# A change to a kernel

A Trainium2 kernel in raw Bass. Each change is traced through the code before it is run; then its result is given, and at the end why.

## The kernel

This version passes the check below. Parts that the changes do not touch are left out, as marked.

~~~python
import math
from contextlib import ExitStack
import concourse.bass as bass
from concourse import mybir
P = 128
ALU = mybir.AluOpType
ACT = mybir.ActivationFunctionType
AX = mybir.AxisListType
F32 = mybir.dt.float32
BF16 = mybir.dt.bfloat16
U8 = mybir.dt.uint8
I32 = mybir.dt.int32
LN_EPS = 1e-5
NORM_EPS = 1e-12
BALL_EPS = 1e-7
SLOPE = 0.2
MASKED = -9e15
def gnn_stack(nc, x_d, adj_d, Qw, Qb, Kw, Kb, Vw, Vb, a_rel, Pw, Pb, w_k, w_q, W2, a2, out_d):
    N, D = x_d.shape
    NT = N // P
    H = a_rel.shape[2]
    DM = Qw.shape[1]
    DC = DM // P
    REL = 2
    E = w_k.shape[1]
    HALF = 512
    TW = 2 * HALF
    NB = N // TW
    PARTS = 3
    DA = D + 1
    DX = D + 2
    RING = 16
    BLOCKS = N // HALF
    PER_HEAD = BLOCKS * NT
    PAIR = 2 * PER_HEAD
    SLOTS = 4
    NQ = 2 * REL * H
    ctx = ExitStack()
    with ctx:
        def sb(name, shape, dt=F32):
            return ctx.enter_context(nc.sbuf_tensor(name, shape, dt))
        big = sb("big", [P, NT * N])
        mask = sb("mask", [P, NT, N], U8)
        x = sb("x_nat", [P, NT, D])
        h = sb("h_nat", [P, NT, DX])
        hT = sb("hT", [P, N])
        work = sb("work", [P, NT, D])
        ident = sb("ident", [P, P])
        identb = sb("identb", [P, P], BF16)
        onesf = sb("onesf", [P, P])
        stat = sb("stat", [P, 8, NT])
        small = sb("small", [P, 64])
        op_l = sb("op_l", [P, 2, N], BF16)
        op_r = sb("op_r", [P, 2, N], BF16)
        wall = sb("wall", [DA, NQ])
        arel = sb("arel", [P, REL, 2 * DC, H])
        pb = sb("pb", [P, D])
        wkq = sb("wkq", [D, 2 * E])
# ... lines 59 to 63 left out
        def part(n, shape=None):
            v = big[:, at[0]:at[0] + n]
            at[0] += n
            return v
# ... lines 68 to 74 left out
        vp = part(NT * H * DA).rearrange("p (h t d) -> p h t d", h=H, t=NT)
        s_nat = part(NQ * NT).rearrange("p (q t) -> p q t", q=NQ)
        s_rem = part(NQ * NT).rearrange("p (q t) -> p q t", q=NQ)
        split = part(NQ * PARTS * NT // 2).bitcast(BF16).rearrange("p (q c t) -> p q c t", q=NQ, c=PARTS)
        splitT = part(NQ * PARTS * NT // 2).bitcast(BF16)
        m_nat = part(REL * H * NT).rearrange("p (q t) -> p q t", q=REL * H)
        m_tmp = part(REL * H * NT).rearrange("p (q t) -> p q t", q=REL * H)
        mT = part(P)
        wload = part(3 * DM).rearrange("p (w n) -> p w n", w=3)[0:DA, :, :]
        wT = part(3 * DC * DA).rearrange("p (w c n) -> p w c n", w=3, c=DC)
        pw = part(DC * D).rearrange("p (c n) -> p c n", c=DC)
        assert at[0] <= H * N
        adjb = ring.rearrange("p r n -> p (r n)").bitcast(BF16).rearrange("p (r n) -> p r n", n=N)
        NADJ = RING * HALF * 2 // N
        eT = big[:, :].rearrange("p (t n) -> p t n", t=NT)
        kqT = op_l[:, :, :].rearrange("p b n -> p (b n)").bitcast(F32)
        qT = op_r[:, :, :].rearrange("p b n -> p (b n)").bitcast(F32)
        y = sb("y_nat", [P, NT, D])
        yT = hT
        at[0] = 0
        lhs3 = part(N)
        rden = part(N)
        rdis = part(N)
        g3 = part(2 * NT * DX).rearrange("p (v t d) -> p v t d", v=2, t=NT)
        NW = 5
# ... lines 100 to 106 left out
        ps = ctx.enter_context(nc.psum_tensor("ps", [P, 8, HALF], F32))
        psb = ps[:, :, :].rearrange("p b n -> p (b n)").bitcast(BF16).rearrange("p (b n) -> p b n", b=8)
        split_d = nc.dram_tensor("split_scratch", [NQ, PARTS, N], BF16, kind="Internal").ap()
        split2_d = nc.dram_tensor("split2_scratch", [4, PARTS, N], BF16, kind="Internal").ap()
        m_d = nc.dram_tensor("max_scratch", [H, N], F32, kind="Internal").ap()
        m2_d = nc.dram_tensor("max2_scratch", [1, N], F32, kind="Internal").ap()
        vp_d = nc.dram_tensor("value_scratch", [H, P, NT * DA], F32, kind="Internal").ap()
# ... lines 114 to 123 left out
        s = {n: ctx.enter_context(nc.semaphore(n)) for n in names}
        adj_in = [ctx.enter_context(nc.semaphore(f"adj_in{n}")) for n in range(NADJ)]
        staged = [s["staged0"], s["staged1"]]
        STAGED = 16 * (4 * 2 + 2)
        def bc(v, n=D):
            return v.unsqueeze(2).to_broadcast([P, NT, n])
        def row_group(op, b, g, r0, n):
            return op[32 * g + r0:32 * g + r0 + n, b, :]
        block = ctx.enter_context(nc.Block())
        @block.sync
        def _(sp):
            def stage(b, sq, s2q, m_row, v_src):
                for g in range(4):
                    sp.dma_start(row_group(op_l, b, g, 0, PARTS), s2q(g // 2)).then_inc(staged[b], 16)
                    sp.dma_start(row_group(op_r, b, g, PARTS, PARTS), sq(g // 2)).then_inc(staged[b], 16)
                sp.dma_start(mrow[:, b, :], m_row.to_broadcast([P, N])).then_inc(staged[b], 16)
                sp.dma_start(vst[:, b, :, :].rearrange("p t d -> p (t d)"), v_src).then_inc(staged[b], 16)
# ... lines 141 to 152 left out
            with nc.allow_non_contiguous_dma(reason="128 values"):
                sp.dma_start(a12[:, :], a2.rearrange("(c p) o -> p (c o)", c=2)).then_inc(s["l12_in"], 16)
            sp.wait_ge(s["split_copied"], 1)
            for c in range(NQ * PARTS * NT // P):
                sp.dma_start(split_d.rearrange("q c (t n) -> (q c t) n", n=P)[c * P:(c + 1) * P, :],
                             splitT[:, c * P:(c + 1) * P]).then_inc(s["rows_out"], 16)
            sp.wait_ge(s["m_copied"], 1)
            sp.dma_start(m_d.rearrange("h (t n) -> (h t) n", n=P), mT[:, :]).then_inc(s["m_out"], 16)
            sp.wait_ge(s["vp_ones"], 1)
            sp.wait_ge(s["vp_read"], NT)
            sp.dma_start(vp_d.rearrange("h p n -> p h n"), vp.rearrange("p h t d -> p h (t d)"))\
                .then_inc(s["vp_out"], 16)
            sp.wait_ge(s["rows_out"], 16 * (NQ * PARTS * NT // P))
            sp.wait_ge(s["m_out"], 16)
            sp.wait_ge(s["vp_out"], 16)
            sp.wait_ge(s["ones"], 3)
            def stage_head(b, head):
                stage(b, lambda r: split_d[bass.ds(head + r * H, 1), :, :].rearrange("o c n -> (o c) n"),
                      lambda r: split_d[bass.ds(head + (REL + r) * H, 1), :, :].rearrange("o c n -> (o c) n"),
                      m_d[bass.ds(head, 1), :], vp_d[bass.ds(head, 1), :, :].rearrange("o p n -> (o p) n"))
            stage_head(0, 0)
            stage_head(1, 1)
            with sp.Fori(1, H // 2) as i:
                for b in range(2):
                    sp.wait_ge(s["acc_free"], i * (2 * BLOCKS) + (b - 1) * BLOCKS)
                    stage_head(b, i * 2 + b)
            sp.wait_ge(s["split_copied"], 2)
            sp.dma_start(split2_d.rearrange("q c (t n) -> (q c t) n", n=P)[0:96, :], splitT[0:96, 0:P])\
                .then_inc(s["rows_out"], 16)
            sp.dma_start(split2_d.rearrange("q c (t n) -> (q c t) n", n=P)[96:192, :], splitT[0:96, P:2 * P])\
                .then_inc(s["rows_out"], 16)
            sp.wait_ge(s["m_copied"], 2)
            sp.dma_start(m2_d.rearrange("h (t n) -> (h t) n", n=P), mT[0:NT, :]).then_inc(s["m_out"], 16)
# ... lines 186 to 188 left out
            for g in range(4):
                sp.dma_start(row_group(op_l, 0, g, 0, PARTS), split2_d[2 + g // 2, :, :]).then_inc(s["ops2"], 16)
                sp.dma_start(row_group(op_r, 0, g, PARTS, PARTS), split2_d[g // 2, :, :]).then_inc(s["ops2"], 16)
            sp.dma_start(mrow[:, 0, :], m2_d[0:1, :].to_broadcast([P, N])).then_inc(s["ops2"], 16)
            sp.wait_ge(s["x_ready"], 4)
            sp.dma_start(out_d.rearrange("(t p) d -> p t d", p=P), x[:, :, :]).then_inc(s["out_done"], 16)
            sp.wait_ge(s["out_done"], 16)
        TILES0 = H * PER_HEAD
        LAG_W, LAG_P = 5, 7
        @block.gpsimd
        def _(pool):
            for t in range(NADJ):
                pool.dma_start(adjb[:, t, :], adj_d[t * P:(t + 1) * P, :]).then_inc(adj_in[t], 16)
            pool.memset(ident[:, :], 0.0).then_inc(s["ids"], 1)
            pool.memset(identb[:, :], 0.0).then_inc(s["ids"], 1)
            pool.wait_ge(s["ids"], 2)
            for m in (ident, identb):
                pool.affine_select(out=m[:, :], in_=m[:, :], compare_op=ALU.not_equal, fill=1.0, base=0,
                                   pattern=[[-1, P]], channel_multiplier=1).then_inc(s["ids2"], 1)
            pool.memset(op_l[:, :, :], 1.0).then_inc(s["ones"], 1)
            pool.memset(op_r[:, :, :], 1.0).then_inc(s["ones"], 1)
            pool.memset(onesf[:, :], 1.0).then_inc(s["ones"], 1)
            for t in range(NADJ, NT):
                pool.wait_ge(s["adj_turned"], 2 * (t - NADJ) + 2)
                pool.dma_start(adjb[:, t % NADJ, :], adj_d[t * P:(t + 1) * P, :])\
                    .then_inc(adj_in[t % NADJ], 16)
            def shift(k, kk, b):
                i0 = kk // NT % BLOCKS * HALF
                pool.wait_ge(s["leaked"], k + 1)
                pool.tensor_tensor(ring[:, kk % RING, :], ring[:, kk % RING, :], mrow[:, b, i0:i0 + HALF],
                                   ALU.subtract).then_inc(s["shifted"], 1)
            with pool.Fori(0, H // 2) as i:
                for kk in range(PAIR):
                    shift(i * PAIR + kk, kk, kk // PER_HEAD)
            pool.wait_ge(s["big_bias"], 1)
            pool.wait_ge(s["e_products"], NB * NT)
            pool.memset(op_l[:, :, :], 1.0).then_inc(s["ones"], 1)
            pool.memset(op_r[:, :, :], 1.0).then_inc(s["ones"], 1)
            for kk in range(PER_HEAD):
                shift(TILES0 + kk, kk, 0)
            for k in range(NB * NT + 1):
                if k < NB * NT:
                    u = k % NW
                    pool.wait_ge(s["logs"], 2 * k + 2)
                    pool.tensor_tensor(wB[:, u, :], wB[:, u, :], wA[:, u, :], ALU.subtract).then_inc(s["ratio"], 1)
                if k >= 1:
                    u = (k - 1) % NW
                    pool.wait_ge(s["l2"], k)
                    pool.tensor_tensor(wD[:, u, :], wD[:, u, :], wC[:, u, :], ALU.subtract).then_inc(s["art"], 1)
        @block.vector
        def _(dve):
            chain = [0]
            def link(ins):
                chain[0] += 1
                ins.then_inc(s["dve_chain"], 1)
                dve.wait_ge(s["dve_chain"], chain[0])
            def ts(out, in_, s1, s2, o0, o1=None):
                if o1 is None:
                    return dve.tensor_scalar(out, in_, s1, None, o0)
                return dve.tensor_scalar(out, in_, s1, s2, o0, o1)
            def tt(out, a, b, op):
                return dve.tensor_tensor(out, a, b, op)
            roots = [0]
            def root(dst, var):
                ts(stat[:, 4, :], var, 1.0, None, ALU.mult).then_inc(s["ln_var"], 1)
                roots[0] += 1
                dve.wait_ge(s["ln_std"], roots[0])
                link(dve.reciprocal(stat[:, 6, :], stat[:, 5, :]))
                link(tt(stat[:, 6, :], stat[:, 6, :], var, ALU.mult))
                link(tt(stat[:, 6, :], stat[:, 6, :], stat[:, 5, :], ALU.add))
                link(ts(stat[:, 6, :], stat[:, 6, :], 0.5, None, ALU.mult))
                link(dve.reciprocal(dst, stat[:, 6, :]))
            def center(v):
                link(dve.reduce_sum(stat[:, 0, :], v, AX.X))
                link(ts(stat[:, 0, :], stat[:, 0, :], 1.0 / D, None, ALU.mult))
                link(tt(work[:, :, :], v, bc(stat[:, 0, :]), ALU.subtract))
            def sum_squares(dst, v, scratch):
                link(tt(scratch, v, v, ALU.mult))
                link(dve.reduce_sum(dst, scratch, AX.X))
            def layer_norm(last=True):
                center(x[:, :, :])
                sum_squares(stat[:, 1, :], work[:, :, :], h[:, :, 0:D])
                link(ts(stat[:, 1, :], stat[:, 1, :], 1.0 / D, LN_EPS, ALU.mult, ALU.add))
                root(stat[:, 2, :], stat[:, 1, :])
                link(tt(work[:, :, :], work[:, :, :], bc(stat[:, 2, :]), ALU.mult))
                r = ts(h[:, :, 0:D], work[:, :, :], 0.0, None, ALU.max)
                if last:
                    r.then_inc(s["h_ready"], 1)
                else:
                    link(r)
            def split3(src, rem, dst):
                link(dve.tensor_copy(dst[:, :, 0, :], src))
                link(tt(rem, src, dst[:, :, 0, :], ALU.subtract))
                link(dve.tensor_copy(dst[:, :, 1, :], rem))
                link(tt(rem, rem, dst[:, :, 1, :], ALU.subtract))
                dve.tensor_copy(dst[:, :, 2, :], rem).then_inc(s["split_ready"], 1)
            def copy_h(n, rows):
                dve.wait_ge(s["h_turned"], n)
                dve.tensor_copy(hT[0:rows, 0:N // 2], ps[0:rows, 0:2, :].rearrange("p b n -> p (b n)"))\
                    .then_inc(s["hT_ready"], 1)
# ... lines 289 to 298 left out
            dve.tensor_copy(wall[:, :], ps[0:DA, 7, 0:NQ]).then_inc(s["wall_ready"], 1)
# ... lines 300 to 307 left out
            RH = REL * H
# ... lines 309 to 316 left out
            link(tt(m_nat, m_nat, m_tmp, ALU.max))
            tt(m_tmp[:, 0:H, :], m_nat[:, 0:H, :], m_nat[:, H:RH, :], ALU.max).then_inc(s["m_ready"], 1)
            dve.wait_ge(s["split_turned"], 1)
            dve.tensor_copy(splitT[:, :], psb[:, 0:2, 0:NQ * PARTS * NT // 2].rearrange("p b n -> p b n"))\
                .then_inc(s["split_copied"], 1)
            dve.wait_ge(s["m_turned"], 1)
            dve.tensor_copy(mT[:, :], ps[:, 7, 0:P]).then_inc(s["m_copied"], 1)
            HB = NT // 2
            for t in range(NT):
                dve.wait_ge(s["adj_turned"], 2 * t + 1)
                dve.tensor_copy(mask[:, 0:HB, t * P:(t + 1) * P],
                                psb[:, 0 + 2 * (t % 2), :].rearrange("p (j n) -> p j n", n=P)).then_inc(s["adj_copied"], 1)
            def select(k, kk):
                jt, i0 = kk % NT, kk // NT % BLOCKS * HALF
                dve.wait_ge(s["scores"], k + 1)
                dve.sem_inc(s["scores_seen"], 1)
                dve.copy_predicated(ps[:, kk % SLOTS, :], mask[:, jt, i0:i0 + HALF], ps[:, 4 + kk % 2, :])\
                    .then_inc(s["selected"], 1)
            def leak(k, kk):
                r = ring[:, kk % RING, :]
                dve.wait_ge(s["relus"], k + 1)
                dve.scalar_tensor_tensor(r, ps[:, kk % SLOTS, :], SLOPE, r, ALU.mult, ALU.add)\
                    .then_inc(s["leaked"], 1)
            def take_sums(k, kk, head):
                blk = kk // NT
                dve.wait_ge(s["products"], k + 1)
                dst = outT[0:DA, bass.ds(head, 1), :] if not isinstance(head, int) else outT[0:DA, head:head + 1, :]
                i0 = blk % BLOCKS * HALF
                dve.tensor_copy(dst.rearrange("p o n -> p (o n)")[:, i0:i0 + HALF], ps[0:DA, 6 + blk % 2, :])\
                    .then_inc(s["acc_free"], 1)
            def tiles(base, n, head0, carried, drain):
                for kk in range(n + (LAG_P + 2 if drain else 0)):
                    if kk < n:
                        select(base + kk, kk)
                    if (kk >= 1 or carried) and kk - 1 < n:
                        leak(base + kk - 1, kk - 1)
                    e = kk - LAG_P - 1
                    if e % NT == NT - 1 and (e >= 0 or carried) and e < n:
                        take_sums(base + e, e, head0 + e // PER_HEAD)
            tiles(0, PAIR, 0, False, False)
            with dve.Fori(1, H // 2) as i:
                tiles(i * PAIR, PAIR, i * 2, True, False)
            tiles(TILES0, 0, H, True, True)
# ... lines 360 to 378 left out
            link(ts(stat[:, 2, :], stat[:, 2, :], 1.0 / NORM_EPS, None, ALU.min))
            tt(h[:, :, 0:D], work[:, :, :], bc(stat[:, 2, :]), ALU.mult).then_inc(s["h_ready"], 1)
            copy_h(2, DA)
            dve.wait_ge(s["kq_done"], 1)
            dve.tensor_copy(kqT[0:E, :], ps[0:E, 0:4, :].rearrange("p b n -> p (b n)")).then_inc(s["kq_ready"], 1)
            dve.wait_ge(s["kqn_done"], 1)
            kq = ps[:, 4, 0:NT * 2 * E]
            v = work[:, :, :].rearrange("p a d -> p (a d)")[:, 0:NT * 2 * E]
            link(dve.tensor_copy(v, kq))
            link(tt(v, v, v, ALU.mult))
            link(dve.reduce_sum(stat[:, 0:2, :].rearrange("p a t -> p (a t)"), v.rearrange("p (m e) -> p m e", e=E), AX.X))
            dve.reduce_max(small[:, 0:2], stat[:, 0:2, :].rearrange("p a t -> p (a t)").rearrange("p (t w) -> p w t", w=2),
                           AX.X).then_inc(s["mx_done"], 1)
            dve.wait_ge(s["big_ready"], 1)
            link(dve.reduce_max(small[0:1, 2:4], ps[0:1, 5, 0:2 * P].rearrange("p (w n) -> p w n", w=2), AX.X))
            tt(small[0:1, 4:5], small[0:1, 2:3], small[0:1, 3:4], ALU.mult).then_inc(s["big_b"], 1)
            dve.wait_ge(s["big_s"], 1)
            ts(small[:, 6:7], ps[:, 5, 2 * P:2 * P + 1], -1.0, None, ALU.mult).then_inc(s["big_bias"], 1)
            for k in range(NB * NT):
                jt, b = k // NB, k % NB
# ... lines 399 to 422 left out
            dve.tensor_copy(w2T[:, :], ps[0:D, 4, 0:D]).then_inc(s["w_copied"], 1)
            dve.wait_ge(s["wa_done"], 2)
            dve.tensor_copy(w2a[:, :], ps[0:D, 5, 0:2]).then_inc(s["wall_ready"], 1)
# ... lines 426 to 445 left out
            dve.tensor_copy(splitT[0:96, 0:2 * P], psb[0:96, 0, 0:2 * P]).then_inc(s["split_copied"], 1)
# ... lines 447 to 469 left out
            LO, HI = 2.0 * math.log(BALL_EPS), 2.0 * math.log(1.0 - 1e-5)
# ... lines 471 to 506 left out
            def dot(dst, a, b):
                link(tt(w3[:, :, :], a, b, ALU.mult))
                link(dve.reduce_sum(dst, w3[:, :, :], AX.X))
# ... lines 510 to 545 left out
        def _(act):
            def root(n):
                act.wait_ge(s["ln_var"], n)
                act.activation(stat[:, 5, :], stat[:, 4, :], ACT.Sqrt).then_inc(s["ln_std"], 1)
            def copy_h(n, rows):
                act.wait_ge(s["h_turned"], n)
                act.activation(hT[0:rows, N // 2:N], ps[0:rows, 2:4, :].rearrange("p b n -> p (b n)"), ACT.Copy)\
                    .then_inc(s["hT_ready"], 1)
            root(1)
            copy_h(1, DA)
            for t in range(NT):
                act.wait_ge(s["vp_done"], t + 1)
                act.activation(vp[:, :, t, 0:D], ps[:, 4 + t % 2, :].rearrange("p (h d) -> p h d", h=H), ACT.Copy)\
                    .then_inc(s["vp_read"], 1)
            HB = NT // 2
            for t in range(NT):
                act.wait_ge(s["adj_turned"], 2 * t + 2)
                act.activation(mask[:, HB:NT, t * P:(t + 1) * P],
                               psb[:, 1 + 2 * (t % 2), :].rearrange("p (j n) -> p j n", n=P), ACT.Copy)\
                    .then_inc(s["adj_copied_b"], 1)
            def tiles(base, n, carried, drain):
                for kk in range(n + (LAG_W if drain else 0)):
                    if kk < n:
                        k = base + kk
                        act.wait_ge(s["selected"], k + 1)
                        if kk >= RING or carried:
                            act.wait_ge(s["products"], k - RING + 1)
                        act.activation(ring[:, kk % RING, :], ps[:, kk % SLOTS, :], ACT.Relu, scale=1.0 - SLOPE)\
                            .then_inc(s["relus"], 1)
                    m = kk - LAG_W
                    if m >= 0 or carried:
                        act.wait_ge(s["shifted"], base + m + 1)
                        act.activation(ring[:, m % RING, :], ring[:, m % RING, :], ACT.Exp).then_inc(s["weights"], 1)
# ... lines 579 to 582 left out
            root(2)
            root(3)
            copy_h(2, DA)
            act.wait_ge(s["kq_t"], 1)
            act.activation(qT[0:E, :], ps[0:E, 4:8, :].rearrange("p b n -> p (b n)"), ACT.Copy).then_inc(s["kq_ready"], 1)
            act.wait_ge(s["big_b"], 1)
            act.activation(small[0:1, 5:6], small[0:1, 4:5], ACT.Sqrt, scale=1.0 / E).then_inc(s["big_b"], 1)
            act.wait_ge(s["big_bias"], 1)
            for k in range(NB * NT):
                jt, b, p2 = k // NB, k % NB, k % 2
# ... lines 593 to 636 left out
        def _(pe):
            def turn(dst_bank, src, rows, sem, n=NT):
                for t in range(n):
                    r = pe.transpose(ps[0:rows, dst_bank + t // 4, t % 4 * P:(t % 4 + 1) * P], src(t), ident[:, :])
                r.then_inc(sem, 1)
# ... lines 642 to 644 left out
                for c in range(DC):
                    r = pe.transpose(ps[:, 4 + n, c * P:c * P + DA], wload[:, n, c * P:(c + 1) * P], ident[0:DA, 0:DA])
            r.then_inc(s["w_turned"], 1)
            pe.wait_ge(s["h_ready"], 1)
            turn(0, lambda t: h[:, t, 0:DA], DA, s["h_turned"])
            pe.wait_ge(s["w_copied"], 1)
            pe.wait_ge(s["a_in"], 16 * 3)
            for n in range(2):
                for r in range(REL):
                    for c in range(DC):
                        o = (n * REL + r) * H
                        m = pe.matmul(ps[0:DA, 7, o:o + H], wT[:, n, c, :], arel[:, r, n * DC + c, :],
                                      start=(c == 0), stop=(c == DC - 1))
            m.then_inc(s["wa_done"], 1)
            for hh in range(H):
                c, p0 = hh // 2, hh % 2 * D
                m = pe.matmul(ps[0:DA, 5 + hh % 2, c * D:(c + 1) * D], wT[p0:p0 + D, 2, c, :], pw[p0:p0 + D, c, :],
                              start=True, stop=True)
            m.then_inc(s["vw_done"], 1)
            pe.wait_ge(s["hT_ready"], 2)
            pe.wait_ge(s["wall_ready"], 1)
            for t in range(NT):
                m = pe.matmul(ps[:, 4, t * NQ:(t + 1) * NQ], hT[0:DA, t * P:(t + 1) * P], wall[:, :], start=True, stop=True)
            m.then_inc(s["s_done"], 1)
            RH = REL * H
            pe.wait_ge(s["mx_done"], 1)
            pe.transpose(ps[0:RH, 7, 0:P], small[:, 0:RH], ident[:, :]).then_inc(s["mx_read"], 1)
            pe.wait_ge(s["mxrow"], 1)
            pe.wait_ge(s["ones"], 3)
            pe.matmul(ps[:, 7, P:P + RH], onesf[0:RH, :], small[0:RH, 24:24 + RH], start=True, stop=True)\
                .then_inc(s["mxb"], 1)
            pe.wait_ge(s["split_ready"], 1)
            flat = split.rearrange("p q c t -> p (q c t)")
            nblk = NQ * PARTS * NT // P
            for c in range(nblk):
                o = c % (nblk // 2) * P
                r = pe.transpose(psb[:, c // (nblk // 2), o:o + P], flat[:, c * P:(c + 1) * P], identb[:, :])
            r.then_inc(s["split_turned"], 1)
            pe.wait_ge(s["m_ready"], 1)
            pe.transpose(ps[:, 7, 0:P], m_tmp[:, 0:H, :].rearrange("p h t -> p (h t)"), ident[:, :]).then_inc(s["m_turned"], 1)
            pe.wait_ge(s["vw_ready"], 1)
            for t in range(NT):
                if t >= 2:
                    pe.wait_ge(s["vp_read"], t - 1)
                pe.matmul(ps[:, 4 + t % 2, :], hT[0:DA, t * P:(t + 1) * P], wload[:, 2, :], start=True, stop=True)\
                    .then_inc(s["vp_done"], 1)
            HB = NT // 2
            pe.wait_ge(s["split_copied"], 1)
            for t in range(NT):
                pe.wait_ge(adj_in[t % NADJ], 16 * (t // NADJ + 1))
                if t >= 2:
                    pe.wait_ge(s["adj_copied"], t - 1)
                    pe.wait_ge(s["adj_copied_b"], t - 1)
                for w in range(2):
                    for j in range(HB):
                        r = pe.transpose(psb[:, w + 2 * (t % 2), j * P:(j + 1) * P],
                                         adjb[:, t % NADJ, (w * HB + j) * P:(w * HB + j + 1) * P], identb[:, :])
                    r.then_inc(s["adj_turned"], 1)
            def score(k, kk, carried):
                jt, i0, b = kk % NT, kk // NT % BLOCKS * HALF, kk // PER_HEAD
                if kk >= SLOTS or carried:
                    pe.wait_ge(s["leaked"], k - SLOTS + 1)
                if kk >= 2 or carried:
                    pe.wait_ge(s["selected"], k - 1)
                for r, bank in ((0, kk % SLOTS), (1, 4 + kk % 2)):
                    p0 = 32 * (2 * r + kk % 2)
                    m = pe.matmul(ps[:, bank, :], op_l[p0:p0 + 2 * PARTS, b, jt * P:(jt + 1) * P],
                                  op_r[p0:p0 + 2 * PARTS, b, i0:i0 + HALF], start=True, stop=True)
                m.then_inc(s["scores"], 1)
            def aggregate(k, kk, acc, carried):
                jt, blk, b = kk % NT, kk // NT, kk // PER_HEAD
                pe.wait_ge(s["weights"], k + 1)
                if jt == 0 and (blk >= 2 or carried):
                    pe.wait_ge(s["acc_free"], acc + blk - 1)
                pe.matmul(ps[0:DA, 6 + blk % 2, :], vst[:, b, jt, :], ring[:, kk % RING, :],
                          start=(jt == 0), stop=(jt == NT - 1)).then_inc(s["products"], 1)
            def tiles(base, n, step, acc, carried, drain):
                for kk in range(n + (LAG_P if drain else 0)):
                    if kk < n:
                        if kk % PER_HEAD == 0 and step is not None:
                            pe.wait_ge(staged[kk // PER_HEAD], (step + 1) * STAGED)
                        score(base + kk, kk, carried)
                    mm = kk - LAG_P
                    if mm >= 0:
                        aggregate(base + mm, mm, acc, carried)
                    elif carried:
                        aggregate(base + mm, mm + PAIR, acc - 2 * BLOCKS, carried)
            pe.wait_ge(s["adj_copied"], NT)
            pe.wait_ge(s["adj_copied_b"], NT)
            pe.wait_ge(s["m_copied"], 1)
            tiles(0, PAIR, 0, 0, False, False)
            with pe.Fori(1, H // 2) as i:
# ... lines 737 to 739 left out
            for t in range(NT):
# ... lines 741 to 745 left out
                r.then_inc(s["out_turned"], 1)
            pe.wait_ge(s["h_ready"], 2)
            turn(0, lambda t: h[:, t, 0:DA], DA, s["h_turned"])
            pe.wait_ge(s["hT_ready"], 4)
            for w, sem in ((1, s["kq_t"]), (0, s["kq_done"])):
                for c in range(4):
                    m = pe.matmul(ps[0:E, 4 * w + c, :], wkq[:, w * E:(w + 1) * E], hT[0:D, c * HALF:(c + 1) * HALF],
                                  start=True, stop=True)
                m.then_inc(sem, 1)
            pe.wait_ge(s["kq_ready"], 2)
            for t in range(NT):
                m = pe.matmul(ps[:, 4, t * 2 * E:(t + 1) * 2 * E], hT[0:D, t * P:(t + 1) * P], wkq[:, :], start=True, stop=True)
            m.then_inc(s["kqn_done"], 1)
            pe.wait_ge(s["mx_done"], 2)
            for w in range(2):
                r = pe.transpose(ps[0:1, 5, w * P:(w + 1) * P], small[:, w:w + 1], ident[:, :])
            r.then_inc(s["big_ready"], 1)
            pe.wait_ge(s["big_b"], 2)
            pe.matmul(ps[:, 5, 2 * P:2 * P + 1], onesf[0:1, :], small[0:1, 5:6], start=True, stop=True).then_inc(s["big_s"], 1)
            pe.wait_ge(s["big_bias"], 1)
            for k in range(NB * NT + 3):
                if k < NB * NT:
                    jt, b, p2 = k // NB, k % NB, k % 2
                    if k >= 2:
                        pe.wait_ge(s["e_exp"], k - 1)
                    for w in range(2):
                        m = pe.matmul(ps[:, 2 * p2 + w, :], qT[0:E, jt * P:(jt + 1) * P],
                                      kqT[0:E, b * TW + w * HALF:b * TW + (w + 1) * HALF], start=True, stop=True)
                    m.then_inc(s["e_scores"], 1)
                if k >= 3:
                    mm = k - 3
# ... lines 777 to 782 left out
            def turn_y(n, rows):
                pe.wait_ge(s["y_read"], 2 * n + 2)
                for t in range(NT):
                    r = pe.transpose(ps[:, t // 4, t % 4 * P:t % 4 * P + rows], yT[0:rows, t * P:(t + 1) * P],
                                     ident[0:rows, 0:rows])
                r.then_inc(s["y_turned"], 1)
# ... lines 789 to 862 left out
_INS = ['x', 'adj', 'L0_gnn_Qw', 'L0_gnn_Qb', 'L0_gnn_Kw', 'L0_gnn_Kb', 'L0_gnn_Vw', 'L0_gnn_Vb', 'L0_gnn_a',
        'L0_gnn_Pw', 'L0_gnn_Pb', 'L1_gnn_w_k', 'L1_gnn_w_q', 'L2_gnn_W', 'L2_gnn_a']
def kernel(**inputs):
# ... lines 866 to 871 left out
    for name in _INS:
        a = _np.ascontiguousarray(inputs[name])
        arrays[f"in_{name}_dram"] = a
        args.append(nc.dram_tensor(f"in_{name}_dram", a.shape, _mybir.dt.from_np(a.dtype), kind="ExternalInput").ap())
    out = nc.dram_tensor("out_dram", inputs["x"].shape, _mybir.dt.float32, kind="ExternalOutput").ap()
# ... lines 877 to 880 left out
~~~

## The check

Each version is built for the chip and then run in the instruction-level simulator with its race detector on. The run must end, and the outputs must be finite and agree with the reference within bounds. A version can fail by a data race, a semaphore race, a deadlock, NaN or inf, wrong values, a read of memory that it has not written, or a refusal by the build. The simulator fills memory that was never written with NaN and refuses most reads of bytes that still belong to an earlier tile.

## Change 1, to the kernel above

~~~diff
--- before.py
+++ after.py
@@ -87,9 +87,16 @@
         adjb = ring.rearrange("p r n -> p (r n)").bitcast(BF16).rearrange("p (r n) -> p r n", n=N)
         NADJ = RING * HALF * 2 // N
         eT = big[:, :].rearrange("p (t n) -> p t n", t=NT)
-        kqT = op_l[:, :, :].rearrange("p b n -> p (b n)").bitcast(F32)
-        qT = op_r[:, :, :].rearrange("p b n -> p (b n)").bitcast(F32)
+        Q_PART, K_PART = (0, 1, 0, 2, 0, 1), (0, 0, 1, 0, 2, 1)
+        ER = len(Q_PART) * E
+        qT, kT = op_l[:, 0, :], op_r[:, 0, :]
         y = sb("y_nat", [P, NT, D])
+        wflat = work[:, :, :].rearrange("p t d -> p (t d)")
+        KQ = NT * 2 * E
+        kq, kq_rem = wflat[:, 0:KQ], wflat[:, KQ:2 * KQ]
+        kq_part = wflat[:, 2 * KQ:2 * KQ + 3 * KQ // 2].bitcast(BF16).rearrange("p (c n) -> p c n", c=PARTS)
+        kq_slot = y[:, :, :].rearrange("p t d -> p (t d)")[:, 0:NT * ER].bitcast(BF16)\
+            .rearrange("p (w t e) -> p w t e", w=2, t=NT)
         yT = hT
         at[0] = 0
         lhs3 = part(N)
@@ -158,24 +165,28 @@
                              splitT[:, c * P:(c + 1) * P]).then_inc(s["rows_out"], 16)
             sp.wait_ge(s["m_copied"], 1)
             sp.dma_start(m_d.rearrange("h (t n) -> (h t) n", n=P), mT[:, :]).then_inc(s["m_out"], 16)
+            sp.wait_ge(s["rows_out"], 16 * (NQ * PARTS * NT // P))
+            sp.wait_ge(s["m_out"], 16)
+            sp.wait_ge(s["ones"], 3)
+            def stage_head(b, head, v_src):
+                stage(b, lambda r: split_d[bass.ds(head + r * H, 1), :, :].rearrange("o c n -> (o c) n"),
+                      lambda r: split_d[bass.ds(head + (REL + r) * H, 1), :, :].rearrange("o c n -> (o c) n"),
+                      m_d[bass.ds(head, 1), :], v_src)
+            def values(head):
+                return vp[:, head, :, :].rearrange("p t d -> p (t d)")
             sp.wait_ge(s["vp_ones"], 1)
             sp.wait_ge(s["vp_read"], NT)
-            sp.dma_start(vp_d.rearrange("h p n -> p h n"), vp.rearrange("p h t d -> p h (t d)"))\
-                .then_inc(s["vp_out"], 16)
-            sp.wait_ge(s["rows_out"], 16 * (NQ * PARTS * NT // P))
-            sp.wait_ge(s["m_out"], 16)
-            sp.wait_ge(s["vp_out"], 16)
-            sp.wait_ge(s["ones"], 3)
-            def stage_head(b, head):
-                stage(b, lambda r: split_d[bass.ds(head + r * H, 1), :, :].rearrange("o c n -> (o c) n"),
-                      lambda r: split_d[bass.ds(head + (REL + r) * H, 1), :, :].rearrange("o c n -> (o c) n"),
-                      m_d[bass.ds(head, 1), :], vp_d[bass.ds(head, 1), :, :].rearrange("o p n -> (o p) n"))
-            stage_head(0, 0)
-            stage_head(1, 1)
+            sp.wait_ge(s["adj_copied"], NT // 2)
+            sp.wait_ge(s["adj_copied_b"], 2 * NT - NT // 2)
+            stage_head(0, 0, values(0))
+            stage_head(1, 1, values(1))
+            for head in range(2, H):
+                sp.dma_start(vp_d[head, :, :], values(head)).then_inc(s["vp_out"], 16)
+            sp.wait_ge(s["vp_out"], 16 * (H - 2))
             with sp.Fori(1, H // 2) as i:
                 for b in range(2):
                     sp.wait_ge(s["acc_free"], i * (2 * BLOCKS) + (b - 1) * BLOCKS)
-                    stage_head(b, i * 2 + b)
+                    stage_head(b, i * 2 + b, vp_d[bass.ds(i * 2 + b, 1), :, :].rearrange("o p n -> (o p) n"))
             sp.wait_ge(s["split_copied"], 2)
             sp.dma_start(split2_d.rearrange("q c (t n) -> (q c t) n", n=P)[0:96, :], splitT[0:96, 0:P])\
                 .then_inc(s["rows_out"], 16)
@@ -194,6 +205,11 @@
             sp.dma_start(out_d.rearrange("(t p) d -> p t d", p=P), x[:, :, :]).then_inc(s["out_done"], 16)
             sp.wait_ge(s["out_done"], 16)
         TILES0 = H * PER_HEAD
+        ADJ_FIRST = 3
+        PROLOGUE = ([("adj", t) for t in range(ADJ_FIRST)] + [("hT", 0)]
+                    + [("value", 0), ("value", 1), ("adj", 3), ("value", 2), ("value", 3), ("adj", 4), ("value", 4),
+                       ("adj", 5), ("max", 0), ("value", 5), ("max", 1), ("value", 6), ("max", 2), ("value", 7)]
+                    + [x for t in range(6, NT) for x in ([("value", t + 2)] if t + 2 < NT else []) + [("adj", t)]])
         LAG_W, LAG_P = 5, 7
         @block.gpsimd
         def _(pool):
@@ -209,7 +225,7 @@
             pool.memset(op_r[:, :, :], 1.0).then_inc(s["ones"], 1)
             pool.memset(onesf[:, :], 1.0).then_inc(s["ones"], 1)
             for t in range(NADJ, NT):
-                pool.wait_ge(s["adj_turned"], 2 * (t - NADJ) + 2)
+                pool.wait_ge(s["adj_turned"], 2 * (t - NADJ + 1))
                 pool.dma_start(adjb[:, t % NADJ, :], adj_d[t * P:(t + 1) * P, :])\
                     .then_inc(adj_in[t % NADJ], 16)
             def shift(k, kk, b):
@@ -317,15 +333,15 @@
             link(tt(m_nat, m_nat, m_tmp, ALU.max))
             tt(m_tmp[:, 0:H, :], m_nat[:, 0:H, :], m_nat[:, H:RH, :], ALU.max).then_inc(s["m_ready"], 1)
             dve.wait_ge(s["split_turned"], 1)
-            dve.tensor_copy(splitT[:, :], psb[:, 0:2, 0:NQ * PARTS * NT // 2].rearrange("p b n -> p b n"))\
-                .then_inc(s["split_copied"], 1)
+            dve.tensor_copy(splitT[:, 0:2 * HALF], psb[:, 4, :])
+            dve.tensor_copy(splitT[:, 2 * HALF:], psb[:, 7, HALF:]).then_inc(s["split_copied"], 1)
             dve.wait_ge(s["m_turned"], 1)
             dve.tensor_copy(mT[:, :], ps[:, 7, 0:P]).then_inc(s["m_copied"], 1)
             HB = NT // 2
-            for t in range(NT):
+            for t in range(NT // 2, NT):
                 dve.wait_ge(s["adj_turned"], 2 * t + 1)
                 dve.tensor_copy(mask[:, 0:HB, t * P:(t + 1) * P],
-                                psb[:, 0 + 2 * (t % 2), :].rearrange("p (j n) -> p j n", n=P)).then_inc(s["adj_copied"], 1)
+                                psb[:, 2 * (t % 2), :].rearrange("p (j n) -> p j n", n=P)).then_inc(s["adj_copied"], 1)
             def select(k, kk):
                 jt, i0 = kk % NT, kk // NT % BLOCKS * HALF
                 dve.wait_ge(s["scores"], k + 1)
@@ -353,6 +369,9 @@
                     e = kk - LAG_P - 1
                     if e % NT == NT - 1 and (e >= 0 or carried) and e < n:
                         take_sums(base + e, e, head0 + e // PER_HEAD)
+            dve.wait_ge(s["vp_out"], 16 * (H - 2))
+            dve.wait_ge(staged[1], STAGED)
+            dve.wait_ge(staged[0], STAGED)
             tiles(0, PAIR, 0, False, False)
             with dve.Fori(1, H // 2) as i:
                 tiles(i * PAIR, PAIR, i * 2, True, False)
@@ -379,16 +398,24 @@
             link(ts(stat[:, 2, :], stat[:, 2, :], 1.0 / NORM_EPS, None, ALU.min))
             tt(h[:, :, 0:D], work[:, :, :], bc(stat[:, 2, :]), ALU.mult).then_inc(s["h_ready"], 1)
             copy_h(2, DA)
-            dve.wait_ge(s["kq_done"], 1)
-            dve.tensor_copy(kqT[0:E, :], ps[0:E, 0:4, :].rearrange("p b n -> p (b n)")).then_inc(s["kq_ready"], 1)
             dve.wait_ge(s["kqn_done"], 1)
-            kq = ps[:, 4, 0:NT * 2 * E]
-            v = work[:, :, :].rearrange("p a d -> p (a d)")[:, 0:NT * 2 * E]
-            link(dve.tensor_copy(v, kq))
-            link(tt(v, v, v, ALU.mult))
-            link(dve.reduce_sum(stat[:, 0:2, :].rearrange("p a t -> p (a t)"), v.rearrange("p (m e) -> p m e", e=E), AX.X))
+            link(dve.tensor_copy(kq, ps[:, 4, 0:KQ]))
+            link(dve.tensor_copy(kq_part[:, 0, :], kq))
+            link(tt(kq_rem, kq, kq_part[:, 0, :], ALU.subtract))
+            link(dve.tensor_copy(kq_part[:, 1, :], kq_rem))
+            link(tt(kq_rem, kq_rem, kq_part[:, 1, :], ALU.subtract))
+            link(dve.tensor_copy(kq_part[:, 2, :], kq_rem))
+            for w, parts in ((1, Q_PART), (0, K_PART)):
+                for n, c in enumerate(parts):
+                    r = dve.tensor_copy(kq_slot[:, w, :, n * E:(n + 1) * E],
+                                        kq_part[:, c, :].rearrange("p (t e) -> p t e", t=NT)[:, :, w * E:(w + 1) * E])
+            r.then_inc(s["kq_done"], 1)
+            link(tt(kq_rem, kq, kq, ALU.mult))
+            link(dve.reduce_sum(stat[:, 0:2, :].rearrange("p a t -> p (a t)"), kq_rem.rearrange("p (m e) -> p m e", e=E), AX.X))
             dve.reduce_max(small[:, 0:2], stat[:, 0:2, :].rearrange("p a t -> p (a t)").rearrange("p (t w) -> p w t", w=2),
                            AX.X).then_inc(s["mx_done"], 1)
+            dve.wait_ge(s["kq_t"], 1)
+            dve.tensor_copy(qT[0:ER, :].rearrange("p (b n) -> p b n", b=2), psb[0:ER, 0:2, :]).then_inc(s["kq_ready"], 1)
             dve.wait_ge(s["big_ready"], 1)
             link(dve.reduce_max(small[0:1, 2:4], ps[0:1, 5, 0:2 * P].rearrange("p (w n) -> p w n", w=2), AX.X))
             tt(small[0:1, 4:5], small[0:1, 2:3], small[0:1, 3:4], ALU.mult).then_inc(s["big_b"], 1)
@@ -551,18 +578,26 @@
                 act.wait_ge(s["h_turned"], n)
                 act.activation(hT[0:rows, N // 2:N], ps[0:rows, 2:4, :].rearrange("p b n -> p (b n)"), ACT.Copy)\
                     .then_inc(s["hT_ready"], 1)
-            root(1)
-            copy_h(1, DA)
-            for t in range(NT):
+            HB = NT // 2
+            def adj_out(t, w):
+                act.wait_ge(s["adj_turned"], 2 * t + w + 1)
+                act.activation(mask[:, w * HB:(w + 1) * HB, t * P:(t + 1) * P],
+                               psb[:, (2 * (t % 2) if t >= ADJ_FIRST else 2) + w, :].rearrange("p (j n) -> p j n", n=P),
+                               ACT.Copy).then_inc(s["adj_copied_b"], 1)
+            def value_out(t):
                 act.wait_ge(s["vp_done"], t + 1)
-                act.activation(vp[:, :, t, 0:D], ps[:, 4 + t % 2, :].rearrange("p (h d) -> p h d", h=H), ACT.Copy)\
+                act.activation(vp[:, :, t, 0:D], ps[:, 5 + t % 2, :].rearrange("p (h d) -> p h d", h=H), ACT.Copy)\
                     .then_inc(s["vp_read"], 1)
-            HB = NT // 2
-            for t in range(NT):
-                act.wait_ge(s["adj_turned"], 2 * t + 2)
-                act.activation(mask[:, HB:NT, t * P:(t + 1) * P],
-                               psb[:, 1 + 2 * (t % 2), :].rearrange("p (j n) -> p j n", n=P), ACT.Copy)\
-                    .then_inc(s["adj_copied_b"], 1)
+            for kind, t in PROLOGUE:
+                if kind == "adj":
+                    for w in range(2):
+                        if w or t < NT // 2:
+                            adj_out(t, w)
+                elif kind == "value":
+                    value_out(t)
+                elif kind == "hT":
+                    root(1)
+                    copy_h(1, DA)
             def tiles(base, n, carried, drain):
                 for kk in range(n + (LAG_W if drain else 0)):
                     if kk < n:
@@ -583,8 +618,9 @@
             root(2)
             root(3)
             copy_h(2, DA)
-            act.wait_ge(s["kq_t"], 1)
-            act.activation(qT[0:E, :], ps[0:E, 4:8, :].rearrange("p b n -> p (b n)"), ACT.Copy).then_inc(s["kq_ready"], 1)
+            act.wait_ge(s["kq_t"], 2)
+            act.activation(kT[0:ER, :].rearrange("p (b n) -> p b n", b=2), psb[0:ER, 2:4, :], ACT.Copy)\
+                .then_inc(s["kq_ready"], 1)
             act.wait_ge(s["big_b"], 1)
             act.activation(small[0:1, 5:6], small[0:1, 4:5], ACT.Sqrt, scale=1.0 / E).then_inc(s["big_b"], 1)
             act.wait_ge(s["big_bias"], 1)
@@ -645,61 +681,82 @@
                 for c in range(DC):
                     r = pe.transpose(ps[:, 4 + n, c * P:c * P + DA], wload[:, n, c * P:(c + 1) * P], ident[0:DA, 0:DA])
             r.then_inc(s["w_turned"], 1)
-            pe.wait_ge(s["h_ready"], 1)
-            turn(0, lambda t: h[:, t, 0:DA], DA, s["h_turned"])
-            pe.wait_ge(s["w_copied"], 1)
-            pe.wait_ge(s["a_in"], 16 * 3)
-            for n in range(2):
-                for r in range(REL):
-                    for c in range(DC):
-                        o = (n * REL + r) * H
-                        m = pe.matmul(ps[0:DA, 7, o:o + H], wT[:, n, c, :], arel[:, r, n * DC + c, :],
-                                      start=(c == 0), stop=(c == DC - 1))
-            m.then_inc(s["wa_done"], 1)
-            for hh in range(H):
-                c, p0 = hh // 2, hh % 2 * D
-                m = pe.matmul(ps[0:DA, 5 + hh % 2, c * D:(c + 1) * D], wT[p0:p0 + D, 2, c, :], pw[p0:p0 + D, c, :],
-                              start=True, stop=True)
-            m.then_inc(s["vw_done"], 1)
-            pe.wait_ge(s["hT_ready"], 2)
-            pe.wait_ge(s["wall_ready"], 1)
-            for t in range(NT):
-                m = pe.matmul(ps[:, 4, t * NQ:(t + 1) * NQ], hT[0:DA, t * P:(t + 1) * P], wall[:, :], start=True, stop=True)
-            m.then_inc(s["s_done"], 1)
             RH = REL * H
-            pe.wait_ge(s["mx_done"], 1)
-            pe.transpose(ps[0:RH, 7, 0:P], small[:, 0:RH], ident[:, :]).then_inc(s["mx_read"], 1)
-            pe.wait_ge(s["mxrow"], 1)
-            pe.wait_ge(s["ones"], 3)
-            pe.matmul(ps[:, 7, P:P + RH], onesf[0:RH, :], small[0:RH, 24:24 + RH], start=True, stop=True)\
-                .then_inc(s["mxb"], 1)
-            pe.wait_ge(s["split_ready"], 1)
-            flat = split.rearrange("p q c t -> p (q c t)")
+            HB = NT // 2
             nblk = NQ * PARTS * NT // P
-            for c in range(nblk):
-                o = c % (nblk // 2) * P
-                r = pe.transpose(psb[:, c // (nblk // 2), o:o + P], flat[:, c * P:(c + 1) * P], identb[:, :])
-            r.then_inc(s["split_turned"], 1)
-            pe.wait_ge(s["m_ready"], 1)
-            pe.transpose(ps[:, 7, 0:P], m_tmp[:, 0:H, :].rearrange("p h t -> p (h t)"), ident[:, :]).then_inc(s["m_turned"], 1)
-            pe.wait_ge(s["vw_ready"], 1)
-            for t in range(NT):
+            def adj_in_rows(t):
+                pe.wait_ge(adj_in[t % NADJ], 16 * (t // NADJ + 1))
+                before = t - 1 if t <= ADJ_FIRST else t - 2
+                if t == ADJ_FIRST + 1:
+                    before = t - 2
+                if before >= 0:
+                    pe.wait_ge(s["adj_copied_b"], min(2 * (before + 1), HB + before + 1))
+                    if before >= HB:
+                        pe.wait_ge(s["adj_copied"], before + 1 - HB)
+                for w in range(2):
+                    bank = (2 * (t % 2) if t >= ADJ_FIRST else 2) + w
+                    for j in range(HB):
+                        r = pe.transpose(psb[:, bank, j * P:(j + 1) * P],
+                                         adjb[:, t % NADJ, (w * HB + j) * P:(w * HB + j + 1) * P], identb[:, :])
+                    r.then_inc(s["adj_turned"], 1)
+            def features():
+                pe.wait_ge(s["h_ready"], 1)
+                pe.wait_ge(s["adj_copied_b"], 2 * ADJ_FIRST)
+                turn(0, lambda t: h[:, t, 0:DA], DA, s["h_turned"])
+                pe.wait_ge(s["w_copied"], 1)
+                pe.wait_ge(s["a_in"], 16 * 3)
+                for n in range(2):
+                    for r in range(REL):
+                        for c in range(DC):
+                            o = (n * REL + r) * H
+                            m = pe.matmul(ps[0:DA, 7, o:o + H], wT[:, n, c, :], arel[:, r, n * DC + c, :],
+                                          start=(c == 0), stop=(c == DC - 1))
+                m.then_inc(s["wa_done"], 1)
+                for hh in range(H):
+                    c, p0 = hh // 2, hh % 2 * D
+                    m = pe.matmul(ps[0:DA, 5 + hh % 2, c * D:(c + 1) * D], wT[p0:p0 + D, 2, c, :], pw[p0:p0 + D, c, :],
+                                  start=True, stop=True)
+                m.then_inc(s["vw_done"], 1)
+                pe.wait_ge(s["hT_ready"], 2)
+                pe.wait_ge(s["wall_ready"], 1)
+                for t in range(NT):
+                    m = pe.matmul(ps[:, 4, t * NQ:(t + 1) * NQ], hT[0:DA, t * P:(t + 1) * P], wall[:, :],
+                                  start=True, stop=True)
+                m.then_inc(s["s_done"], 1)
+            def value_rows(t):
+                pe.wait_ge(s["vw_ready"], 1)
                 if t >= 2:
                     pe.wait_ge(s["vp_read"], t - 1)
-                pe.matmul(ps[:, 4 + t % 2, :], hT[0:DA, t * P:(t + 1) * P], wload[:, 2, :], start=True, stop=True)\
+                pe.matmul(ps[:, 5 + t % 2, :], hT[0:DA, t * P:(t + 1) * P], wload[:, 2, :], start=True, stop=True)\
                     .then_inc(s["vp_done"], 1)
-            HB = NT // 2
-            pe.wait_ge(s["split_copied"], 1)
-            for t in range(NT):
-                pe.wait_ge(adj_in[t % NADJ], 16 * (t // NADJ + 1))
-                if t >= 2:
-                    pe.wait_ge(s["adj_copied"], t - 1)
-                    pe.wait_ge(s["adj_copied_b"], t - 1)
-                for w in range(2):
-                    for j in range(HB):
-                        r = pe.transpose(psb[:, w + 2 * (t % 2), j * P:(j + 1) * P],
-                                         adjb[:, t % NADJ, (w * HB + j) * P:(w * HB + j + 1) * P], identb[:, :])
-                    r.then_inc(s["adj_turned"], 1)
+            def maxima(step):
+                if step == 0:
+                    pe.wait_ge(s["mx_done"], 1)
+                    pe.transpose(ps[0:RH, 7, 0:P], small[:, 0:RH], ident[:, :]).then_inc(s["mx_read"], 1)
+                    pe.wait_ge(s["split_ready"], 1)
+                    flat = split.rearrange("p q c t -> p (q c t)")
+                    for c in range(nblk):
+                        bank, o = (4, c * P) if c < 8 else (7, HALF + (c - 8) * P)
+                        r = pe.transpose(psb[:, bank, o:o + P], flat[:, c * P:(c + 1) * P], identb[:, :])
+                    r.then_inc(s["split_turned"], 1)
+                elif step == 1:
+                    pe.wait_ge(s["mxrow"], 1)
+                    pe.wait_ge(s["ones"], 3)
+                    pe.matmul(ps[:, 7, P:P + RH], onesf[0:RH, :], small[0:RH, 24:24 + RH], start=True, stop=True)\
+                        .then_inc(s["mxb"], 1)
+                else:
+                    pe.wait_ge(s["m_ready"], 1)
+                    pe.transpose(ps[:, 7, 0:P], m_tmp[:, 0:H, :].rearrange("p h t -> p (h t)"), ident[:, :])\
+                        .then_inc(s["m_turned"], 1)
+            for kind, t in PROLOGUE:
+                if kind == "adj":
+                    adj_in_rows(t)
+                elif kind == "value":
+                    value_rows(t)
+                elif kind == "max":
+                    maxima(t)
+                else:
+                    features()
             def score(k, kk, carried):
                 jt, i0, b = kk % NT, kk // NT % BLOCKS * HALF, kk // PER_HEAD
                 if kk >= SLOTS or carried:
@@ -729,8 +786,8 @@
                         aggregate(base + mm, mm, acc, carried)
                     elif carried:
                         aggregate(base + mm, mm + PAIR, acc - 2 * BLOCKS, carried)
-            pe.wait_ge(s["adj_copied"], NT)
-            pe.wait_ge(s["adj_copied_b"], NT)
+            pe.wait_ge(s["adj_copied"], NT - HB)
+            pe.wait_ge(s["adj_copied_b"], NT + HB)
             pe.wait_ge(s["m_copied"], 1)
             tiles(0, PAIR, 0, 0, False, False)
             with pe.Fori(1, H // 2) as i:
@@ -747,30 +804,29 @@
             pe.wait_ge(s["h_ready"], 2)
             turn(0, lambda t: h[:, t, 0:DA], DA, s["h_turned"])
             pe.wait_ge(s["hT_ready"], 4)
-            for w, sem in ((1, s["kq_t"]), (0, s["kq_done"])):
-                for c in range(4):
-                    m = pe.matmul(ps[0:E, 4 * w + c, :], wkq[:, w * E:(w + 1) * E], hT[0:D, c * HALF:(c + 1) * HALF],
-                                  start=True, stop=True)
-                m.then_inc(sem, 1)
-            pe.wait_ge(s["kq_ready"], 2)
             for t in range(NT):
                 m = pe.matmul(ps[:, 4, t * 2 * E:(t + 1) * 2 * E], hT[0:D, t * P:(t + 1) * P], wkq[:, :], start=True, stop=True)
             m.then_inc(s["kqn_done"], 1)
+            pe.wait_ge(s["kq_done"], 1)
+            for bank, w in ((0, 1), (2, 0)):
+                for t in range(NT):
+                    r = pe.transpose(psb[0:ER, bank + t // 8, t % 8 * P:(t % 8 + 1) * P], kq_slot[:, w, t, :], identb[:, :])
+                r.then_inc(s["kq_t"], 1)
             pe.wait_ge(s["mx_done"], 2)
             for w in range(2):
                 r = pe.transpose(ps[0:1, 5, w * P:(w + 1) * P], small[:, w:w + 1], ident[:, :])
             r.then_inc(s["big_ready"], 1)
             pe.wait_ge(s["big_b"], 2)
             pe.matmul(ps[:, 5, 2 * P:2 * P + 1], onesf[0:1, :], small[0:1, 5:6], start=True, stop=True).then_inc(s["big_s"], 1)
-            pe.wait_ge(s["big_bias"], 1)
+            pe.wait_ge(s["kq_ready"], 2)
             for k in range(NB * NT + 3):
                 if k < NB * NT:
                     jt, b, p2 = k // NB, k % NB, k % 2
                     if k >= 2:
                         pe.wait_ge(s["e_exp"], k - 1)
                     for w in range(2):
-                        m = pe.matmul(ps[:, 2 * p2 + w, :], qT[0:E, jt * P:(jt + 1) * P],
-                                      kqT[0:E, b * TW + w * HALF:b * TW + (w + 1) * HALF], start=True, stop=True)
+                        m = pe.matmul(ps[:, 2 * p2 + w, :], qT[0:ER, jt * P:(jt + 1) * P],
+                                      kT[0:ER, b * TW + w * HALF:b * TW + (w + 1) * HALF], start=True, stop=True)
                     m.then_inc(s["e_scores"], 1)
                 if k >= 3:
                     mm = k - 3
~~~

### Trace

1. Hunks in order.
   - Setup: `Q_PART`, `K_PART`, `ER = 6E`. `qT`/`kT` become bf16 views of `op_l`/`op_r`. `kq`, `kq_rem`, `kq_part` lie in `work`, `kq_slot` in `y`.
   - SP: heads 0 and 1 are staged from `vp` in SBUF; heads 2..H-1 go through `vp_d`; there are new waits on `adj_copied` and `adj_copied_b`.
   - `PROLOGUE` interleaves adjacency, value, maxima and feature work.
   - Pool: a rewritten wait.
   - DVE: `splitT` is read from banks 4 and 7; DVE takes adjacency only for t >= 8; three waits precede `tiles`; the kq split is new.
   - ACT: `adj_out` and `value_out` follow the list; the kT copy is new.
   - PE: the prologue becomes functions; value banks are 5 and 6; split goes to banks 4 and 7; the kq transposes are new.

2. Sizes. Banks 0:4 of 512 give N = 2048, so NT = 16. `m_tmp[:, 0:H]` flattened to 128 columns gives H = 8. The value bank of 512 columns gives D = 64, DA = 65. NQ = 32, nblk = 12, HB = 8, NADJ = 8. Work holds 1024 words, and `2*KQ + 3*KQ/2` fits for E <= 9. With E = 8: KQ = 256, the end is 896, ER = 48, and `kq_slot` takes 768 of 1024 words. E is not printed, so this fit rests on E.

3. Adjacency counters. ACT increments `adj_copied_b` twice for t = 0..7 (16) and once for t = 8..15 (8), total 24. SP asks `2*NT - NT//2` = 24 and PE `NT + HB` = 24. DVE gives 8 on `adj_copied`, and both engines ask 8. The Pool wait `2*(t-NADJ+1)` equals the old value, and list order keeps adj t ascending, so `adj_turned` keeps its meaning.

4. Adjacency banks. t = 0, 1, 2 and 3 use banks 2 and 3; t = 4 uses 0 and 1; t = 5 uses 2 and 3.
   - t = 1 waits for 2, t = 2 for 4, t = 3 for 6.
   - t = 4 waits for 6, and its banks 0 and 1 last held h, covered by `pe.wait_ge(s["hT_ready"], 2)`.
   - t = 5 has before = 3 and waits for 8.
   - t = 9: min(16, 16) = 16.
   - t = 10: min(18, 17) = 17 and `adj_copied` >= 1.
   - t = 15 has before 13: 22 and 6.
   - `features` waits for 6 before writing banks 0..3.
   No bank is reused early.

5. Does the new order deadlock? ACT takes adj 0..2, then `root(1)`; PE takes adj 0..2, then waits `h_ready`, which needs that root. PE value 2 waits `vp_read` 1, and ACT has value 0 before it. adj 10 needs DVE past `m_copied`, and max 2 is earlier on PE. `maxima(0)` waits `split_ready` before PE serves `mxrow`; the DVE order of `split3` against the `mxb` wait is left out (kernel), so that order is not settled here. The wait for `identb`, used earlier than before, is left out too.

6. Are vp bytes overwritten while being copied? `take_sums` writes `outT`, possibly over `vp`; its allocation is left out. DVE first waits `vp_out` 96 (six DMAs) and both `staged` at 160 (ten DMAs each). The next staging increments need `acc_free` >= 4, after DVE passes these waits. Full counts only, so no later DMA can fill them. The loop reads `vp_d` heads 2..7, all written.

7. Value banks 5 and 6: `vw_done` writes them, `vw_ready` is awaited before value 0, and t >= 2 waits `vp_read` t-1. Later scores and products in banks 4..7 follow `adj_copied_b` 24 and `m_copied`. This holds if the unprinted copy behind `vw_ready` is the reader.

8. Layer-1 kq. kqn writes bank 4 after `hT_ready` 4. DVE chains the splits with `link`. The twelve slot copies are disjoint; the last increments `kq_done`, and the DVE queue is FIFO. The transposes write psb banks 0,1 (w=1, q) and 2,3 (w=0, k), 8 × 128 = 1024 bf16 per bank, output dtype matching. The pairs are q0k0, q1k0, q0k1, q2k0, q0k2, q1k1: the right six. DVE copies q after `kq_t` 1 while PE writes banks 2,3, different banks. PE then waits `kq_ready` 2, so scores at k = 0 (banks 0,1) and k = 1 (banks 2,3) follow both copies. The lost `big_bias` wait is recovered by ACT, which waits for it before the exponentials.

9. Split in bank 7. For c = 8..11, `bank, o = ... (7, HALF + (c - 8) * P)` gives bf16 columns 512..1023, i.e. fp32 columns 256..511. DVE copies them by `psb[:, 7, HALF:]`, the sizes agreeing at 1024 + 512 = 1536. Bytes do not overlap `ps[:, 7, 0:P]`. But is the bank shared in time? PE max 2 waits only `m_ready`, then transposes into `ps[:, 7, 0:P]`. On DVE `m_ready` is incremented by the tt before `dve.tensor_copy(splitT[:, 0:2 * HALF], psb[:, 4, :])` and before the copy from bank 7. `split_copied` is not awaited by PE there; the former `pe.wait_ge(s["split_copied"], 1)` is gone, and split formerly sat in banks 0 and 1. So a PE write to bank 7 and a DVE read of bank 7, all quadrants, have no ordering between them.

10. How likely is overlap? If PE is ready at `m_ready`, its short write lands during DVE's bank-4 copy of 1024 elements, which is much longer. If PE is held, for example value 6 awaiting `vp_read` 5 behind ACT's adjacency copies, the write may land on the bank-7 copy. The Trainium skill's PSUM page says any two engines on one bank × quadrant at once collide, disjoint columns included, and should be guarded by bank.

11. A second exposure: after `split_ready` PE writes bank 7 columns 256.. while DVE may read the `mx_read` transpose in `ps[0:RH, 7, 0:P]`. Whether DVE reads it before or after `split3` is left out, so this only adds weight.

12. Weighing: counters, staging and kq arithmetic close. The fault met first is the unordered bank-7 pair of PE's max 2 transpose and DVE's `splitT` copy. Its bytes are disjoint, so a purely byte-wise check would let it through. A bank conflict is forecast, with considerable doubt.

Verdict before the run: it fails with a data race (chance of passing: 46 in 100).

### Result

The version failed with a data race.

~~~text
PsumBankConflict: PSUM bank conflict (core 0): DVE READ(ps) and the earlier PE WRITE(ps) both use PSUM bank 7, partitions 0-31, and nothing orders them: the earlier instruction is PE instruction #182 and engine DVE is only synchronized with PE instructions through #170.
Prior Instruction I-6743 :  PE Matmult out=[dt.bfloat16@ps_set+8064:[[8192, 128], [1, 128]]] in=[dt.bfloat16@identb_set:[[128, 128], [1, 128]], dt.bfloat16@big_set+20096:[[65536, 128], [1, 128]]] start_tensor_calc=True stop_tensor_calc=True is_transpose=True tile_size=(128, 128) tile_position=(0, 0)  update:S[split_turned]++1
Current Instruction I-1109 : DVE TensorReduce wait:S[mx_read]>=1 out=[dt.float32@small_set+20:[[64, 16], [1, 1]]] in=[dt.float32@ps_set+3584:[[4096, 16], [1, 128]]] op=AluOpType.max axis=AxisListType.X  update:S[dve_chain]++1
~~~

## Trying a fix

Step 11 found it: offset 8064 is chunk 11 in bank 7, by PE #182; the DVE TensorReduce waits only for `mx_read`, matching #170. PE needs `mxrow`, likely sent after that read, before splitting. Step 9's twin pair needs `split_copied` before max 2. No other bank is free.

~~~diff
--- before.py
+++ after.py
@@ -735,4 +735,5 @@
                     pe.transpose(ps[0:RH, 7, 0:P], small[:, 0:RH], ident[:, :]).then_inc(s["mx_read"], 1)
                     pe.wait_ge(s["split_ready"], 1)
+                    pe.wait_ge(s["mxrow"], 1)
                     flat = split.rearrange("p q c t -> p (q c t)")
                     for c in range(nblk):
@@ -747,4 +748,5 @@
                 else:
                     pe.wait_ge(s["m_ready"], 1)
+                    pe.wait_ge(s["split_copied"], 1)
                     pe.transpose(ps[:, 7, 0:P], m_tmp[:, 0:H, :].rearrange("p h t -> p (h t)"), ident[:, :])\
                         .then_inc(s["m_turned"], 1)
~~~

With `mxrow` awaited, the bank 7 chunks follow the reduce; the later `mxb` matmul puts them before the next DVE read. Max 2 then follows both split copies. No deadlock shows: `mx_read` is sent before the new wait, and DVE sends `split_copied` before it waits for `m_turned`. The risk is a left-out line behind `mxrow`, or a fault in the staging or the new kq path that the stop hid. Chance of passing: 77 in 100.

The patched version passed the check.

The run confirms that both waits together give no reported race and no deadlock; neither was tested alone, and the patched version was not run on a chip. The patch cures the fault. It gives up overlap: the eight bank-4 transposes wait for `mxrow` too, though only bank 7's four need it, and max 2 waits for both `splitT` copies. That `mxrow` follows the reduce was a guess at left-out lines.

## Why change 1 failed

The deciding rule, from the Trainium skill's PSUM page, is that two engines on one bank and quadrant need an ordering even at disjoint columns. Before the change the split transposes went to banks 0 and 1, and PE waited for `mxrow` before them.

On a chip, if the two overlap in time, the PSUM page gives `PSUM_COLLISION`, status 1004 and wrong data for the reader; not run there.

The trace in hindsight. The forecast of a data race was right, but the pair ranked first was not the reported one. Step 11 held the reported pair and left it open because DVE's order is left out; the result settles that the reduce comes after `split_ready`.

Step 12 is false in "The fault met first is the unordered bank-7 pair of PE's max 2 transpose and DVE's `splitT` copy": the pair of step 11 was met first.

Step 9's own race follows from the printed lines, but the run stopped before it. The patched version orders that pair by the wait for `split_copied`.

The order that step 5 left open caused no deadlock in the patched version, which ran to its end. Step 2's fit still rests on a guessed E = 8, and step 7's on an unprinted copy; the pass showed no fault at either.

To carry over. When a change moves writes into a PSUM bank that also holds another result, or drops or moves a wait around them, check that every access by another engine to the same bank and quadrants is ordered against them, not only accesses to the same columns.
